# A change to a kernel

A Trainium2 kernel in raw Bass. Each change is traced through the code before it is run; then its result is given, and at the end why.

## The inputs

The reference program's inputs, by name, type and shape:

~~~text
x: float32 [100000, 128]
src: int32 [25000]
dst: int32 [25000]
edge_attr_3: float32 [25000, 3]
L0_gnn_W1: float32 [128, 128]
L0_gnn_att1: float32 [256]
L0_gnn_b1: float32 [128]
L0_gnn_W2: float32 [128, 128]
L0_gnn_att2: float32 [256]
L0_gnn_b2: float32 [128]
L0_gnn_prelu_a: float32 []
L1_gnn_W1: float32 [131, 128]
L1_gnn_b1: float32 [128]
L1_gnn_W2: float32 [128, 128]
L1_gnn_b2: float32 [128]
L1_gnn_gamma: float32 [128]
L1_gnn_beta: float32 [128]
~~~

## The kernel

This version passes the check below. Parts that the changes do not touch are left out, as marked.

~~~python
import concourse.bass as bass
import concourse.mybir as mybir
from contextlib import ExitStack
F32 = mybir.dt.float32
F16 = mybir.dt.float16
I32 = mybir.dt.int32
ALU = mybir.AluOpType
ACT = mybir.ActivationFunctionType
AX = mybir.AxisListType
P = 128
N = 100000
D = 128
E = 25000
T = 196
# ... lines 15 to 19 left out
LOW_BITS = 15
LOW = 2 ** LOW_BITS - 1
WIDE = 256
MERGED = 512
HALF = P // 2
ABSENT = EP
ROWS = EP + P
W = 132
EPS = 1e-5
LAST = P - 1
LEFT = E - LAST * T
HUGE = 1.0e38
PARTS = 2
PT = T // PARTS
DVE_END, POOL_END = 20, 50
G = 7
C = T // G
# ... lines 37 to 43 stand in the diff
    def __init__(self, n=0):
        self.n, self.base, self.start = n, 0, 0
    def next(self, by=1):
        self.n += by
        return self.base + self.n
    def loop(self, turn, each):
        self.start = self.base + self.n
        self.base, self.n = turn * each + self.start, 0
    def end(self, turns, each):
        assert self.n == each, (self.n, each)
        self.base, self.n = self.start + turns * each, 0
class Finished(Tally):
    def __init__(self, eng, sem, n=0):
        Tally.__init__(self, n)
        self.eng, self.sem = eng, sem
    def after(self, ins):
        ins.then_inc(self.sem, 1)
        self.eng.wait_ge(self.sem, self.next())
def over_chunks(eng, body, tallies=()):
    turns = C // 2 - 1
    with eng.Fori(0, turns, 1) as i:
        for tally, each in tallies:
            tally.loop(i, 2 * each)
        body(i * 2, 0, False)
        body(i * 2 + 1, 1, False)
    for tally, each in tallies:
        tally.end(turns, 2 * each)
    body(C - 2, 0, False)
    body(C - 1, 1, True)
def turns(eng, n, depth, body, tallies=(), unrolled=0):
    warm = depth + depth % 2
    def live(c):
        return [0 <= c - k < n for k in range(depth + 1)]
# ... lines 77 to 89 stand in the diff
    if not isinstance(value, int) or value > 0:
        eng.wait_ge(sem, value)
def squares(nc, fin, rows, less_mean, unused, total):
    for g, place in enumerate(unused):
        ins = nc.scalar.activation(place, rows[:, g, :], ACT.Square, bias=less_mean[:, g:g + 1],
                                   accum_out=total[:, g:g + 1])
    fin.after(ins)
def semaphore(nc, ctx, name):
    handle = nc.alloc_semaphore(name)
    ctx.callback(nc.clear_and_free_semaphores, [handle])
    return handle
def phase(nc):
    ctx = ExitStack()
    ctx.callback(nc.all_engine_barrier, sem_only=True)
    return ctx
def row(ap):
    return ap.rearrange("p a n -> p (a n)")
def program(nc, x, src, dst, edge_attr, w1, att1, b1, w2, att2, b2, prelu_a,
            m1, mb1, m2, mb2, gamma, beta, out):
    ctx = ExitStack()
    with ctx:
        def sb(name, shape, dt=F32):
            return ctx.enter_context(nc.sbuf_tensor(name, shape, dt))
        def dram(name, shape, dt=F32):
            return nc.dram_tensor(name, shape, dt, kind="Internal").ap()
        big = sb("big", [P, T + 1, W])
# ... lines 116 to 122 left out
        before = sb("before", [P, P])
# ... lines 124 to 133 left out
        rows_ = {n: sb("row_" + n, [P, D]) for n in ("b1", "b2", "mb2", "gamma", "beta", "wi1", "wj1", "wi2", "wj2")}
# ... lines 135 to 141 left out
        orders = {}
        for o in ("d", "s"):
            orders[o] = {n: sb(f"{o}_{n}", [P, T]) for n in
                         ("prev", "new", "same", "next", "runs", "tail", "fix", "start")}
            orders[o].update({n: sb(f"{o}_{n}", [P, P]) for n in ("from_before", "from_later", "sel_before", "sel_later")})
            orders[o].update({n: sb(f"{o}_{n}", [P, 1]) for n in ("has_new",)})
            orders[o]["extra"] = sb(f"{o}_extra", [P, W])
# ... lines 149 to 153 left out
        ai, aj, top, ex, coef = (sb(n, [P, T]) for n in ("ai", "aj", "top", "ex", "coef"))
# ... lines 155 to 171 left out
        B = dict(locals())
# ... lines 173 to 179 left out
def shifted_loads(eng, dest, source, sem):
    eng.dma_start(dest[0:1, 1:T], source[0:T - 1].rearrange("(p t) -> p t", p=1)).then_inc(sem, 16)
    eng.dma_start(dest[1:LAST, :], source[T - 1:LAST * T - 1].rearrange("(p t) -> p t", t=T)).then_inc(sem, 16)
    eng.dma_start(dest[LAST:P, 0:LEFT + 1], source[LAST * T - 1:E].rearrange("(p t) -> p t", p=1)).then_inc(sem, 16)
# ... lines 184 to 194 left out
class RowSort:
    def __init__(self, nc, ctx, B, name, banks, signs, work, ready, home, aside):
        self.nc, self.B, self.aside = nc, B, aside
        self.banks, self.signs, self.work, self.ready, self.home = banks, signs, work, ready, home
        self.shown, self.turned, self.homeward, self.back = (
            semaphore(nc, ctx, f"{name}_{n}") for n in ("shown", "turned", "homeward", "back"))
    def vector(self, dve, fin, source):
        v, at = self.nc.vector, 0
        fin.after(v.tensor_scalar(self.work[0][:, :], source, self.signs[:, 0:1], None, ALU.mult))
        for level in range(1, 9):
# ... lines 205 to 208 left out
            at = 1 - at
            distance = size // 4
            while distance >= 1:
                fin.after(exchange(v, *pairs_at(self.work[at][:, :], distance), *pairs_at(self.work[1 - at][:, :], distance)))
                at, distance = 1 - at, distance // 2
        for level in range(9, 16):
# ... lines 215 to 220 left out
            while distance > 1:
                fin.after(exchange(v, *taken, *pairs_at(self.work[at][:, :], distance)))
                taken, at, distance = pairs_at(self.work[at][:, :], distance // 2), 1 - at, distance // 2
# ... lines 224 to 227 left out
            while distance > 1:
                fin.after(exchange(v, *taken, *pairs_at(self.work[at][:, :], distance)))
                taken, at, distance = pairs_at(self.work[at][:, :], distance // 2), 1 - at, distance // 2
# ... lines 231 to 243 left out
class Carry:
    def __init__(self, nc, ctx, B, name, bank):
        self.nc, self.B, self.bank = nc, B, bank
        self.last_up, self.row_up, self.most_up, self.col_up = (
            semaphore(nc, ctx, f"{name}_{n}") for n in ("last", "row", "most", "col"))
# ... lines 249 to 263 left out
class Flags:
    def __init__(self, nc, ctx, B, o, diag):
        self.nc, self.B, self.o = nc, B, o
        self.own, self.cols_up, self.rows_up, self.sent, self.came = (
            semaphore(nc, ctx, f"{o}_f_{n}") for n in ("own", "cols", "rows", "sent", "came"))
        self.diag_f, self.diag_l = diag[:, 0:P], diag[:, P:2 * P]
        self.ones_t, self.spare, self.heads = B["top"], B["ex"], B["coef"]
    def vector(self, dve):
        nc, B, o = self.nc, self.B, self.o
        q, ps = B["orders"][o], B["ps"]
        key = B["dst_key"] if o == "d" else B["s_key"]
        first, last = key[:, 0:1], key[:, T - 1:T]
        fin = Finished(dve, self.own)
# ... lines 277 to 295 left out
        fin.after(nc.vector.scalar_tensor_tensor(out=self.heads[:, :], in0=key[:, :], scalar=-float(PAD_KEY),
                                                 in1=q["new"][:, :], op0=ALU.add, op1=ALU.mult))
        fin.after(nc.vector.tensor_scalar(target[:, :], self.heads[:, :], float(PAD_KEY), None, ALU.add))
    def tensor(self, pe):
        nc, B, ps = self.nc, self.B, self.B["ps"]
# ... lines 301 to 303 left out
        pe.wait_ge(self.own, 4)
        propagate_pe(pe, nc, B, self.o, self.spare, self.sent, self.came, 1)
class Weights:
    def __init__(self, nc, ctx, B, space, zeros):
        self.nc, self.B = nc, B
        self.att_bc = [space[0][:, n * P:n * P + P] for n in range(4)]
        self.wt = [space[1][:, n * P:n * P + P] for n in range(2)]
        self.junk, self.unused = (space[1][:, n * P:n * P + P] for n in (2, 3))
# ... lines 312 to 314 left out
        self.up, self.turned, self.copied, self.spread, self.rows_up, self.absent_row, self.stored = (
            semaphore(nc, ctx, "w_" + n) for n in ("up", "turned", "copied", "spread", "rows_up", "absent_row", "stored"))
    def load(self, sp):
        B = self.B
# ... lines 319 to 328 left out
    def store(self, sp):
        B = self.B
        sp.wait_ge(self.absent_row, 2)
        sp.dma_start(B["hidden"][EP:ROWS, :], self.hid_row[:, :]).then_inc(self.stored, 16)
        sp.dma_start(B["hidden_aj"][EP:ROWS, :], B["aj_absent"][:, :]).then_inc(self.stored, 16)
        sp.dma_start(B["mixed"][EP:ROWS, :], self.zero_row).then_inc(self.stored, 16)
        sp.dma_start(B["mixed_m"][EP:ROWS, :], self.zero_row).then_inc(self.stored, 16)
        sp.wait_ge(self.stored, 64)
    def vector(self, dve, fin):
        nc, B, rows_, ps = self.nc, self.B, self.B["rows_"], self.B["ps"]
# ... lines 339 to 350 left out
        fin.after(nc.vector.tensor_scalar(self.junk, rows_["beta"][:, :], 1.0 / D, 0.0, ALU.mult, ALU.add,
                                          accum_out=B["beta_mean"][:, :]))
        fin.after(nc.vector.tensor_scalar(self.junk, rows_["b1"][:, :], -1.0, 0.0, ALU.mult, ALU.max))
        fin.after(nc.vector.scalar_tensor_tensor(out=self.hid_row[:, 0:D], in0=self.junk, scalar=B["drop"][:, 0:1],
                                                 in1=rows_["b1"][:, :], op0=ALU.mult, op1=ALU.add))
# ... lines 356 to 358 left out
        nc.vector.scalar_tensor_tensor(
            out=self.unused, in0=self.hid_row[:, 0:D], scalar=1.0, in1=rows_["wi2"][:, :],
            op0=ALU.mult, op1=ALU.mult, accum_out=self.hid_row[:, D:D + 1]).then_inc(self.absent_row, 2)
    def tensor(self, pe):
        nc, B, ps = self.nc, self.B, self.B["ps"]
# ... lines 364 to 372 left out
def shifted_loads(eng, dest, source, sem):
    eng.dma_start(dest[0:1, 1:T], source[0:T - 1].rearrange("(p t) -> p t", p=1)).then_inc(sem, 16)
    eng.dma_start(dest[1:LAST, :], source[T - 1:LAST * T - 1].rearrange("(p t) -> p t", t=T)).then_inc(sem, 16)
    eng.dma_start(dest[LAST:P, 0:LEFT + 1], source[LAST * T - 1:E].rearrange("(p t) -> p t", p=1)).then_inc(sem, 16)
def loads(eng, dest, source, first, t, sem):
    rows, left = E // t, E % t
    eng.dma_start(dest[first:first + rows, :], source[0:rows * t].rearrange("(p t) -> p t", t=t)).then_inc(sem, 16)
    eng.dma_start(dest[first + rows:first + rows + 1, 0:left], source[rows * t:E].rearrange("(p t) -> p t", p=1))\
       .then_inc(sem, 16)
def indices(nc, B):
    with phase(nc) as ctx:
        def sb(name, shape, dt=F32):
            return ctx.enter_context(nc.sbuf_tensor(name, shape, dt))
        def sem(name):
            return semaphore(nc, ctx, "i_" + name)
# ... lines 388 to 405 left out
        filled, own, made, pool_own = (sem(n) for n in ("filled", "own", "made", "pool_own"))
# ... lines 407 to 412 left out
        big_in = [sem(f"big{n}") for n in range(4)]
# ... lines 414 to 501 left out
        def quarter(ap):
            return ap.rearrange("p (h n) -> p h n", n=P)
        @block.vector
        def _(dve):
# ... lines 506 to 555 left out
            first = quarter(fs[3][:, :])[:, :, 0:HALF]
# ... lines 557 to 561 left out
            at = 0
            for step in range(1, 16):
# ... lines 564 to 568 left out
                at = 1 - at
# ... lines 570 to 598 left out
            at = 1 - at
            for step in range(15, 0, -1):
                distance = HALF >> step if step < 7 else MERGED >> (step - 6)
                given = (sbuf_pairs(v, fin, ps[6], distance, fs[2][:, 0:WIDE]) if step == 6
                         else pairs_at(merge[at][:, :], distance))
                last = unswapped(step, *given, *pairs_at(merge[1 - at][:, :], distance))
                at = 1 - at
# ... lines 606 to 610 left out
            low, high = quarter(merge[at][:, :])[:, :, 0:HALF], quarter(merge[at][:, :])[:, :, HALF:P]
            to = quarter(merge[1 - at][:, :])[:, :, HALF:P][:, :, ::-1]
# ... lines 613 to 635 left out
            fin.after(v.tensor_copy(B["orders"]["d"]["prev"][:, :], prev_i[:, :]))
            fin.after(v.memset(B["orders"]["d"]["prev"][0:1, 0:1], -1.0))
# ... lines 638 to 662 left out
            pe.wait_ge(r_home, 1)
            for h in range(4):
                ins = t.transpose(ps[7][0:HALF, h * P:h * P + P], merge[0][:, h * P + HALF:h * P + P], ident[:, :])
            ins.then_inc(r_back, 1)
            src_carry.tensor(pe, scan_w, WIDE)
            by_edge.tensor(pe)
            weights.tensor(pe)
            d_flags.tensor(pe)
            s_flags.tensor(pe)
def gather_dst(nc, B):
    big, ai, aj, rows_ = B["big"], B["ai"], B["aj"], B["rows_"]
    with phase(nc) as ctx:
        def sem(n):
            return semaphore(nc, ctx, "gd_" + n)
        ring = ctx.enter_context(nc.sbuf_tensor("gd_ring", [P, RING, D], F32))
        junk = [B["tmp_all"][:, g * D:g * D + D] for g in range(G - 1)] + [B["top"][:, 0:D]]
# ... lines 679 to 699 stand in the diff
            for t in range(T):
# ... lines 701 to 707 stand in the diff
                                      in_offset=bass.IndirectOffsetOnAxis(ap=B["dst_gather"][:, t:t + 1], axis=0))\
# ... lines 709 to 726 stand in the diff
            bare.scalar(act)
        @block.tensor
        def _(pe):
            bare.tensor(pe)
        @block.sync
        def _(sp):
            for q in range(C):
                for g in range(G):
                    sp.wait_ge(ring_in[(q % 2) * G + g], 16 * (q // 2) + 16)
                sp.dma_start(table[:, q * G:q * G + G, :], ring[:, (q % 4) * G:(q % 4) * G + G, :])\
                  .then_inc(ring_out[q % 4], 16)
            for n in range(4):
                sp.wait_ge(ring_out[n], 16 * (C // 4))
            sp.wait_ge(packed, 1)
            sp.dma_start(B["record"].rearrange("(p t) c -> p t c", t=T), rec[:, :, :]).then_inc(stored, 16)
            sp.wait_ge(stored, 16)
def propagate(dve, nc, B, o, fin, values, out, spare, sent, came, turn):
    q = B["orders"][o]
# ... lines 745 to 748 left out
    fin.after(nc.vector.scalar_tensor_tensor(out=out[:, :], in0=q["runs"][:, :], scalar=B["ps"][turn][:, 0:1],
                                             in1=out[:, :], op0=ALU.mult, op1=ALU.add))
def propagate_pe(pe, nc, B, o, spare, sent, came, turn):
    pe.wait_ge(sent, turn)
    nc.tensor.matmul(B["ps"][turn][:, 0:1], B["orders"][o]["from_before"][:, :], spare[:, 0:1],
                     start=True, stop=True).then_inc(came, 1)
def edge_logits(dve, nc, B, fin, ai, aj, out, spare):
    fin.after(nc.vector.tensor_tensor(spare, ai, aj, ALU.add))
    fin.after(nc.vector.scalar_tensor_tensor(out=out, in0=spare, scalar=0.2, in1=spare, op0=ALU.mult, op1=ALU.max))
def running_sums(nc, B, o, scale, name, more=None):
    q, big = B["orders"][o], B["big"]
    dve_end, pool_end = (DVE_END, POOL_END) if more is None else (22, 22)
    with phase(nc) as ctx:
        def sem(n):
            return semaphore(nc, ctx, name + n)
        own, act_scaled, pool_scaled, summed, extra_up = (
            sem(n) for n in ("own", "act_scaled", "pool_scaled", "summed", "extra"))
        extra = more(ctx) if more is not None else None
        mask = ctx.enter_context(nc.sbuf_tensor(name + "mask", [P, PARTS, PT + 1], F32))
        block = ctx.enter_context(nc.Block())
        def scale_rows(v, part, first, last):
            a, b = part * PT + first, part * PT + last
            factor = scale[:, a:b].rearrange("p (t a) -> p t a", a=1).to_broadcast([P, b - a, D])
            return v.tensor_tensor(big[:, a:b, 0:D], big[:, a:b, 0:D], factor, ALU.mult)
        if scale is not None:
            @block.scalar
            def _(act):
                for part in reversed(range(PARTS)):
                    with act.Fori(0, (PT - pool_end) // 4, 1) as i:
                        for j in range(4):
                            at = bass.ds(i * 4 + part * PT + pool_end + j, 1)
                            nc.scalar.activation(row(big[:, at, 0:D]), row(big[:, at, 0:D]), ACT.Copy, scale=scale[:, at])\
                                .then_inc(act_scaled, 1)
            @block.gpsimd
            def _(gp):
                if extra is None:
                    for part in reversed(range(PARTS)):
                        scale_rows(nc.gpsimd, part, DVE_END, POOL_END).then_inc(pool_scaled, 1)
                if extra is not None:
                    extra.gather(gp)
        @block.vector
        def _(dve):
            fin = Finished(dve, own)
            nc.vector.memset(mask[:, :, PT], 0.0)
            fin.after(nc.vector.tensor_copy(mask[:, :, 0:PT], q["next"][:, :].rearrange("p (k t) -> p k t", t=PT)))
            for n, part in enumerate(reversed(range(PARTS))):
                if scale is not None:
                    fin.after(scale_rows(nc.vector, part, 0, dve_end))
                    dve.wait_ge(act_scaled, (n + 1) * (PT - pool_end))
                    if extra is None:
# ... lines 799 to 812 left out
def conv_rows(nc, B):
    big, aj = B["big"], B["aj"]
    with phase(nc) as ctx:
        def sem(n):
            return semaphore(nc, ctx, "e1_" + n)
        rows_in = [sem(f"rows{n}") for n in range(4)]
        aj_in = [sem(f"aj{n}") for n in range(4)]
        bare = BareRows(nc, ctx, B, "c1")
# ... lines 821 to 848 left out
def conv_edges(nc, B, layer):
    q, big, ps = B["orders"]["d"], B["big"], B["ps"]
    ai, aj, top, ex, tmp = B["ai"], B["aj"], B["top"], B["ex"], B["tmp"]
    if layer == 1:
        conv_rows(nc, B)
    with phase(nc) as ctx:
        def sem(n):
            return semaphore(nc, ctx, f"m{layer}_" + n)
        own, cols_up, rows_up, shifted, exp_up = (sem(n) for n in ("own", "cols", "rows", "shifted", "exp"))
# ... lines 858 to 908 left out
    with phase(nc) as ctx:
        fixed, stored = (semaphore(nc, ctx, n) for n in (f"w{layer}_fixed", f"w{layer}_stored"))
# ... lines 911 to 917 left out
        def _(dve):
            with dve.Fori(0, T // 14, 1) as i:
                for j in range(14):
                    t = i * 14 + j
                    nc.vector.scalar_tensor_tensor(
                        out=row(big[:, bass.ds(t, 1), 0:130]), in0=q["extra"][:, 0:130], scalar=q["fix"][:, bass.ds(t, 1)],
                        in1=row(big[:, bass.ds(t, 1), 0:130]), op0=ALU.mult, op1=ALU.add).then_inc(fixed, 1)
# ... lines 925 to 929 left out
        def _(sp):
            store_sums(sp, B, layer, stored, fixed)
            sp.wait_ge(stored, 16 * 7)
class Records:
    def __init__(self, nc, ctx, B, share):
        self.nc, self.B = nc, B
        self.first, self.n = sum(SHARES[:share]), SHARES[share]
        self.inn = [semaphore(nc, ctx, f"rec{share}_in{k}") for k in range(4)]
# ... lines 938 to 946 left out
    def arrived(self, eng):
        for k in range(4):
            eng.wait_ge(self.inn[k], 16 * len(range(k, self.n, 4)))
def store_sums(sp, B, layer, stored, fixed):
    table = B["sums"][layer].rearrange("(p t) d -> p t d", t=T)
    part = T // 7
    for c in range(7):
        sp.wait_ge(fixed, part * (c + 1))
        sp.dma_start(table[:, part * c:part * c + part, :], B["big"][:, part * c:part * c + part, :]).then_inc(stored, 16)
def conv_nodes(nc, B, layer):
    q, big, ps, tmp = B["orders"]["s"], B["big"], B["ps"], B["tmp"]
    ai, coef, top, ex = B["ai"], B["coef"], B["top"], B["ex"]
    with phase(nc) as ctx:
        def sem(n):
            return semaphore(nc, ctx, f"n{layer}_" + n)
        big_in = [sem(f"big{n}") for n in range(4)]
        bare = BareRows(nc, ctx, B, f"n{layer}")
# ... lines 964 to 986 left out
    with phase(nc) as ctx:
        def sem(n):
            return semaphore(nc, ctx, f"a{layer}_" + n)
        own, shifted, exp_up, sent, came = (sem(n) for n in ("own", "shifted", "exp", "sent", "came"))
        block = ctx.enter_context(nc.Block())
        @block.vector
        def _(dve):
# ... lines 994 to 997 left out
            nc.vector.tensor_tensor(tmp[1][:, :], ex[:, :], big[:, 0:T, 130], ALU.subtract).then_inc(shifted, 1)
# ... lines 999 to 1025 left out
def first_rows(nc, B):
    ps, rows_ = B["ps"], B["rows_"]
    with phase(nc) as ctx:
        def sem(n):
            return semaphore(nc, ctx, "h_" + n)
        def sb(n, shape):
            return ctx.enter_context(nc.sbuf_tensor("h_" + n, shape, F32))
        own, fixed, turned, copied, product, biased, active, dotted = (
            sem(n) for n in ("own", "fixed", "turned", "copied", "product", "biased", "active", "dotted"))
        stored = [sem(f"stored{n}") for n in range(2)]
# ... lines 1036 to 1042 left out
        junk = sb("junk", [P, 2 * G, D])
# ... lines 1044 to 1046 left out
        def _(dve):
# ... lines 1048 to 1050 left out
            def body(c, pair, slot, live):
                newest, second, third = live
                other = 1 - slot
                if newest:
                    wait(dve, turned, c - 1)
# ... lines 1056 to 1058 left out
                if third:
                    dve.wait_ge(active, c - 1)
                    dve.wait_ge(biased, c - 1)
                    wait(dve, stored[slot], (pair - 1) * 16)
                    wait(dve, kept, c - 2)
# ... lines 1064 to 1066 left out
                    for g in range(G):
                        at = bass.ds(c * G + (g - 2 * G), 1)
# ... lines 1069 to 1074 left out
                    ins.then_inc(dotted, 1)
                    dve.wait_ge(dotted, c - 1)
                    nc.vector.tensor_copy(B["ai2_s"][:, bass.ds(c * G - 2 * G, G)], hid[slot][:, :, D]).then_inc(kept, 1)
# ... lines 1078 to 1088 left out
        def _(pe):
            def body(c, pair, slot, live):
                if not live[0]:
                    return
                pe.wait_ge(fixed, c + 1)
                for g, o in enumerate(bank_rows(ps, 2 * slot)):
                    ins = nc.tensor.transpose(o, full[slot][:, g, 0:D], B["ident"][:, :])
                ins.then_inc(turned, 1)
                pe.wait_ge(copied, c + 1)
                wait(pe, biased, c - 1)
                for g, o in enumerate(bank_rows(ps, 4 + 2 * slot)):
                    ins = nc.tensor.matmul(o, flipped[slot][:, g * D:g * D + D], B["w1s"][:, :], start=True, stop=True)
                ins.then_inc(product, 1)
            turns(pe, C, 2, body)
        @block.scalar
        def _(act):
            def body(c, pair, slot, live):
                other = 1 - slot
                if live[0]:
                    act.wait_ge(turned, c + 1)
                    wait(act, product, c - 1)
                    nc.scalar.activation(flipped[slot][:, 0:4 * D], ps[2 * slot][:, 0:4 * D], ACT.Copy)
                    nc.scalar.activation(flipped[slot][:, 4 * D:G * D], ps[2 * slot + 1][:, 0:3 * D], ACT.Copy)\
                        .then_inc(copied, 1)
                if live[1]:
                    act.wait_ge(biased, c)
                    nc.scalar.activation(below[other][:, :, :], pre[other][:, :, :], ACT.Relu, scale=-1.0)\
                        .then_inc(active, 1)
            turns(act, C, 2, body)
        @block.sync
        def _(sp):
            table = B["hidden"][0:EP, :].rearrange("(p t) c -> p t c", t=T)
            def body(c, slot, last):
                sp.wait_ge(dotted, c + 1)
                sp.dma_start(table[:, bass.ds(c * G, G), :], hid[slot][:, :, :]).then_inc(stored[slot], 16)
# ... lines 1124 to 1126 left out
            for n in range(2):
                sp.wait_ge(stored[n], 16 * (C // 2))
def wide(ap, g):
    return ap.rearrange("p (a d) -> p a d", a=1).to_broadcast([ap.shape[0], g, D])
class BareRows:
    def __init__(self, nc, ctx, B, name, beside=None):
        self.nc, self.B, self.n, self.beside = nc, B, BARE_CHUNKS[name], beside
        order = list(BARE_CHUNKS)
        assert sum(BARE_CHUNKS.values()) == DC and self.n % 2 == 0
        self.first = sum(BARE_CHUNKS[k] for k in order[:order.index(name)])
        def sem(n):
            return semaphore(nc, ctx, f"z{name}_" + n)
        def sb(n, shape):
            return ctx.enter_context(nc.sbuf_tensor(f"z{name}_" + n, shape, F32))
        self.own, self.act_own, self.x_free, self.below_up, self.clipped, self.mean_up, self.var_up = (
            sem(n) for n in ("own", "act_own", "x_free", "below_up", "clipped", "mean_up", "var_up"))
        self.roots_up, self.roots_turned, self.roots_row, self.factor_up, self.u_up, self.u_var_up, self.done, self.spread_up = (
            sem(n) for n in ("roots_up", "roots_turned", "roots_row", "factor_up", "u_up", "u_var_up", "done", "spread_up"))
        self.x_in, self.stored = ([sem(f"{n}{k}") for k in range(2)] for n in ("x_in", "stored"))
        self.x, self.v, self.result = ([sb(f"{n}{k}", [DP, DG, D]) for k in range(2)] for n in ("x", "v", "result"))
        self.below = sb("below", [DP, DG, D])
        self.factor, self.unused = ([B["ps"][first + g // 4][0:DP, (g % 4) * D:(g % 4) * D + D] for g in range(DG)]
                                    for first in (0, 3))
        self.mean = [sb(f"mean{k}", [DP, DG]) for k in range(2)]
        self.sum, self.squares, self.u_sum, self.u_mean, self.u_squares, self.u_dev, self.u_inv = (
            sb(n, [DP, DG]) for n in ("sum", "squares", "u_sum", "u_mean", "u_squares", "u_dev", "u_inv"))
        self.dev, self.inv = sb("dev", [DP, 2, DG]), sb("inv", [DP, 4, 32])
        self.spread, self.inv_row = sb("spread", [P, DG, D]), sb("inv_row", [P, DP])
    def vector(self, dve):
        v, B = self.nc.vector, self.B
        fin = Finished(dve, self.own)
        b2, beta = B["rows_"]["b2"][0:DP, :], B["rows_"]["beta"][0:DP, :]
        v.memset(self.inv[:, :, :], 0.0)
        v.memset(self.spread[64:P, :, :], 0.0)
        for g in range(DG):
            v.tensor_scalar(self.spread[0:32, g, :], B["ones"][0:32, :], B["ident"][0:32, g:g + 1], None, ALU.mult)
            ins = v.tensor_scalar(self.spread[32:64, g, :], B["rows_"]["gamma"][32:64, :], B["ident"][32:64, 32 + g:33 + g],
                                  None, ALU.mult)
        ins.then_inc(self.spread_up, 1)
        dve.wait_ge(self.spread_up, 1)
# ... lines 1167 to 1174 stand in the diff
            if middle:
                dve.wait_ge(self.var_up, c - 1)
                v.reciprocal(self.inv[:, 0:2, 0:DG], self.dev[:, :, :]).then_inc(self.roots_up, 1)
            if new:
                dve.wait_ge(self.clipped, c)
                dve.wait_ge(self.x_free, c)
                for g in range(DG):
                    ins = v.scalar_tensor_tensor(out=self.v[other][:, g, :], in0=self.below[:, g, :],
                                                 scalar=B["drop"][0:DP, 0:1], in1=self.v[other][:, g, :],
                                                 op0=ALU.mult, op1=ALU.add, accum_out=self.sum[:, g:g + 1])
# ... lines 1185 to 1190 stand in the diff
            if old:
                dve.wait_ge(self.u_var_up, c - 2)
                fin.after(v.reciprocal(self.u_inv[:, :], self.u_dev[:, :]))
                result = self.result[other]
                for g in range(DG):
                    ins = v.tensor_scalar(result[:, g, :], result[:, g, :], self.u_mean[:, g:g + 1],
                                          self.u_inv[:, g:g + 1], ALU.add, ALU.mult)
                ins.then_inc(self.done, 1)
            if middle:
                dve.wait_ge(self.factor_up, c - 1)
                if old:
                    dve.wait_ge(self.done, c - 2)
                wait(dve, self.stored[slot], (pair - 1) * 16)
                u = self.result[slot]
                for g in range(DG):
                    ins = v.scalar_tensor_tensor(out=u[:, g, :], in0=self.v[slot][:, g, :], scalar=self.mean[slot][:, g:g + 1],
                                                 in1=self.factor[g], op0=ALU.add, op1=ALU.mult,
                                                 accum_out=self.u_sum[:, g:g + 1])
# ... lines 1209 to 1213 left out
    def scalar(self, act):
        a, B = self.nc.scalar, self.B
        fin = Finished(act, self.act_own)
        eps, eps_sq = B["eps"][0:DP, 0:1], B["eps_sq"][0:DP, 0:1]
        def body(c, pair, slot, live):
            ahead, new, middle, old = live
            other = 1 - slot
            if middle:
                act.wait_ge(self.roots_turned, c - 1)
                a.activation(self.inv_row[:, :], B["ps"][6][:, 0:DP], ACT.Copy).then_inc(self.roots_row, 1)
            if new:
                act.wait_ge(self.mean_up, c)
                if self.beside is not None and (not isinstance(c, int) or c + 1 < self.n):
                    act.wait_ge(self.x_free, c)
                    self.load(act, c + 1, other)
                squares(self.nc, fin, self.v[other], self.mean[other], self.unused, self.squares)
                a.activation(self.dev[:, 0, :], self.squares[:, :], ACT.Sqrt, bias=eps, scale=1.0 / D)
                a.activation(self.dev[:, 1, :], self.squares[:, :], ACT.Sqrt, bias=eps_sq, scale=(1.0 + EPS) / D)\
                    .then_inc(self.var_up, 1)
                act.wait_ge(self.var_up, c)
            if ahead:
                act.wait_ge(self.below_up, c + 1)
                a.activation(self.below[:, :, :], self.below[:, :, :], ACT.Relu, scale=-1.0).then_inc(self.clipped, 1)
            if middle:
                act.wait_ge(self.u_up, c - 1)
                if old and self.beside is not None:
                    self.store(act, c - 3, other)
                squares(self.nc, fin, self.result[slot], self.u_mean, self.unused, self.u_squares)
                a.activation(self.u_dev[:, :], self.u_squares[:, :], ACT.Sqrt, bias=eps, scale=1.0 / D)\
                    .then_inc(self.u_var_up, 1)
            elif old and self.beside is not None:
                self.store(act, c - 3, other)
        if self.beside is not None:
# ... lines 1247 to 1249 left out
        if self.beside is not None:
            for slot in range(2):
                act.wait_ge(self.stored[slot], 16 * (self.n // 2))
    def at(self, table, c):
        rows = DP * DG
        flat = table[self.first * rows:(self.first + self.n) * rows, :].rearrange("(c p g) d -> c p g d", p=DP, g=DG)
        return flat[bass.ds(c, 1), :, :, :].rearrange("c p g d -> (c p) g d")
    def load(self, eng, c, slot):
        eng.dma_start(self.x[slot][:, :, :], self.at(self.B["x"], c)).then_inc(self.x_in[slot], 16)
    def store(self, eng, c, slot):
        eng.wait_ge(self.done, c + 1)
        eng.dma_start(self.at(self.B["out"], c), self.result[slot][:, :, :]).then_inc(self.stored[slot], 16)
    def tensor(self, pe):
        t, ps = self.nc.tensor, self.B["ps"]
        pe.wait_ge(self.spread_up, 1)
        def body(c, pair, slot, live):
            if not live[2]:
                return
            pe.wait_ge(self.roots_up, c - 1)
            t.transpose(ps[6][:, 0:DP], self.inv[:, :, :].rearrange("p k g -> p (k g)"), self.B["ident"][0:DP, 0:DP])\
             .then_inc(self.roots_turned, 1)
            pe.wait_ge(self.roots_row, c - 1)
            for bank in range(3):
                first, last = bank * 4, min(bank * 4 + 4, DG)
                ins = t.matmul(ps[bank][0:DP, 0:(last - first) * D], self.inv_row[:, :],
                               self.spread[:, first:last, :].rearrange("p g d -> p (g d)"), start=True, stop=True)
            ins.then_inc(self.factor_up, 1)
        turns(pe, self.n, 3, body)
    def sync(self, sp):
# ... lines 1279 to 1296 left out
        for slot in range(2):
            sp.wait_ge(self.stored[slot], 16 * (self.n // 2))
def second_rows(nc, B):
    ps, rows_ = B["ps"], B["rows_"]
    with phase(nc) as ctx:
        def sem(n):
            return semaphore(nc, ctx, "g_" + n)
        def sb(n, shape):
            return ctx.enter_context(nc.sbuf_tensor("g_" + n, shape, F32))
        own, act_own, fixed, turned, copied, product, biased, added, clipped, mean_up, var_up, roots_up = (
            sem(n) for n in ("own", "act_own", "fixed", "turned", "copied", "product", "biased", "added", "clipped",
                             "mean_up", "var_up", "roots_up"))
        y_up, y_turned, y_copied, y_product, m_up, factor_up, u_up, u_var_up, done, z_free = (
# ... lines 1310 to 1325 left out
        def _(dve):
# ... lines 1327 to 1331 left out
            def body(c, pair, slot, live):
# ... lines 1333 to 1350 left out
                if third:
                    fin.after(vec.reciprocal(inv[:, :, :], dev[:, :, :]))
                    dve.sem_inc(roots_up, 1)
                    wait(dve, y_stored[slot], (pair - 1) * 16)
                    wait(dve, y_turned, c - 2)
# ... lines 1356 to 1359 left out
                if newest:
                    wait(dve, turned, c - 1)
# ... lines 1362 to 1364 left out
                if oldest:
# ... lines 1366 to 1370 left out
                    ins.then_inc(done, 1)
                if second:
                    dve.wait_ge(clipped, c)
                    dve.wait_ge(added, c * 2)
                    for g in range(G):
                        ins = vec.scalar_tensor_tensor(out=v[other][:, g, :], in0=pre[:, g, :], scalar=B["drop"][:, 0:1],
                                                       in1=v[other][:, g, :], op0=ALU.mult, op1=ALU.add,
                                                       accum_out=total[:, g:g + 1])
# ... lines 1379 to 1381 left out
                if third:
                    dve.wait_ge(factor_up, c - 1)
                    wait(dve, z_free, c - 3)
                    if oldest:
                        dve.wait_ge(done, c - 2)
# ... lines 1387 to 1396 left out
        def _(pe):
            def body(c, pair, slot, live):
                newest, second, third, oldest = live
                if third:
                    pe.wait_ge(y_up, c - 1)
                    wait(pe, y_copied, c - 2)
                    for g, o in enumerate(bank_rows(ps, 4)):
                        ins = nc.tensor.transpose(o, ys[slot][:, g, :], B["ident"][:, :])
                    ins.then_inc(y_turned, 1)
                if newest:
                    pe.wait_ge(fixed, c + 1)
                    wait(pe, copied, c)
                    for g, o in enumerate(bank_rows(ps, 0)):
                        ins = nc.tensor.transpose(o, full[slot][:, g, 0:D], B["ident"][:, :])
                    ins.then_inc(turned, 1)
                    pe.wait_ge(copied, c + 1)
                    wait(pe, biased, c)
                    for g, o in enumerate(bank_rows(ps, 2)):
                        ins = nc.tensor.matmul(o, flipped[:, g * D:g * D + D], B["w2s"][:, :], start=True, stop=True)
                    ins.then_inc(product, 1)
                if third:
                    pe.wait_ge(y_copied, c - 1)
                    wait(pe, m_up, c - 2)
                    for g, o in enumerate(bank_rows(ps, 6)):
                        ins = nc.tensor.matmul(o, y_flipped[:, g * D:g * D + D], B["m1s"][:, :], start=True, stop=True)
                    ins.then_inc(y_product, 1)
            turns(pe, C, 3, body)
        def copy_flipped(dest, first, sem_up):
            nc.scalar.activation(dest[:, 0:4 * D], ps[first][:, 0:4 * D], ACT.Copy)
            nc.scalar.activation(dest[:, 4 * D:G * D], ps[first + 1][:, 0:3 * D], ACT.Copy).then_inc(sem_up, 1)
        @block.scalar
        def _(act):
            fin = Finished(act, act_own)
            def body(c, pair, slot, live):
                newest, second, third, oldest = live
                if second:
                    act.wait_ge(added, c * 2)
                    nc.scalar.activation(pre[:, :, :], pre[:, :, :], ACT.Relu, scale=-1.0).then_inc(clipped, 1)
                if third:
                    act.wait_ge(roots_up, c - 1)
                    for g in range(G):
                        ins = nc.scalar.activation(factor[:, g, :], rows_["gamma"][:, :], ACT.Identity,
                                                   bias=inv[:, 0, g:g + 1], scale=inv[:, 1, g:g + 1])
                    ins.then_inc(factor_up, 1)
                    act.wait_ge(y_turned, c - 1)
                    wait(act, y_product, c - 2)
                    copy_flipped(y_flipped, 4, y_copied)
                if newest:
                    act.wait_ge(turned, c + 1)
                    wait(act, product, c)
                    copy_flipped(flipped, 0, copied)
                if second:
                    act.wait_ge(mean_up, c)
                    squares(nc, fin, v[1 - slot], mean[1 - slot], [pre[:, g, :] for g in range(G)], sq)
                    nc.scalar.activation(dev[:, 0, :], sq[:, :], ACT.Sqrt, bias=B["eps"][:, 0:1], scale=1.0 / D)
                    nc.scalar.activation(dev[:, 1, :], sq[:, :], ACT.Sqrt, bias=B["eps_sq"][:, 0:1],
                                         scale=(1.0 + EPS) / D).then_inc(var_up, 1)
                if third:
                    act.wait_ge(u_up, c - 1)
                    squares(nc, fin, result[slot], u_mean, [factor[:, g, :] for g in range(G)], u_sq)
                    nc.scalar.activation(u_dev[:, :], u_sq[:, :], ACT.Sqrt, bias=B["eps"][:, 0:1], scale=1.0 / D)\
                        .then_inc(u_var_up, 1)
                    act.wait_ge(y_product, c - 1)
                    wait(act, m_stored, (c - 2) * 16)
                    copy_flipped(ms, 6, m_up)
            turns(act, C, 3, body, [(fin, 2)])
        @block.sync
        def _(sp):
# ... lines 1465 to 1473 left out
            def at(table, c):
                return table.rearrange("(p t) d -> p t d", t=T)[:, bass.ds(c * G, G), :]
            def body(c, slot, last):
                sp.wait_ge(y_up, c + 1)
                sp.dma_start(at(B["mixed"][0:EP, :], c), ys[slot][:, :, :]).then_inc(y_stored[slot], 16)
                sp.wait_ge(m_up, c + 1)
                sp.dma_start(at(B["mixed_m"][0:EP, :], c), ms[:, :].rearrange("p (g d) -> p g d", d=D)).then_inc(m_stored, 16)
            over_chunks(sp, body)
            sp.wait_ge(attr_in, 16 * (2 + 2 * G))
            for n in range(2):
                sp.wait_ge(y_stored[n], 16 * (C // 2))
            sp.wait_ge(m_stored, 16 * C)
        @block.gpsimd
        def _(gp):
            def gather(c):
                for g in range(G):
                    wait(gp, x_in[g], 16 * c)
# ... lines 1491 to 1494 left out
            for c in range(C + 3):
                if c < C:
                    wait(gp, added, 2 * c - 2)
# ... lines 1498 to 1503 left out
def scatter_chunk(gp, B, name, result, done, scattered, c):
    gp.wait_ge(done, c + 1)
    for g in range(G):
        t = c * G + g
        gp.indirect_dma_start(out=B["out"], out_offset=bass.IndirectOffsetOnAxis(ap=B[name][:, t:t + 1], axis=0),
                              in_=result[c % 2][:, g, :], in_offset=None, bounds_check=N - 1, oob_is_err=False)\
# ... lines 1510 to 1514 left out
def edge_network(nc, B):
    ps, rows_, big = B["ps"], B["rows_"], B["big"]
    with phase(nc) as ctx:
        def sem(n):
            return semaphore(nc, ctx, "u_" + n)
        def sb(n, shape):
            return ctx.enter_context(nc.sbuf_tensor("u_" + n, shape, F32))
        own, act_own, cleared, sliced, turned, copied, product, summed = (
            sem(n) for n in ("own", "act_own", "cleared", "sliced", "turned", "copied", "product", "summed"))
        big_in = [sem(f"big{n}") for n in range(G)]
# ... lines 1525 to 1544 left out
        def _(sp):
            table = B["x_dst"].rearrange("(p t) d -> p t d", t=T)
            def rows_of(c, pair, slot, live):
                new, _, old = live
                if new:
                    wait(sp, x_free, c - 1)
# ... lines 1551 to 1608 left out
            def body(c, slot, last):
                pe.wait_ge(sliced, c + 1)
                nc.tensor.transpose(ps[slot][0:4 * G, 0:P], piece[slot][:, :], B["ident"][:, :]).then_inc(turned, 1)
                pe.wait_ge(copied, c + 1)
                for n, wd in ((0, 4 * D), (1, 3 * D)):
                    ins = nc.tensor.matmul(ps[2 + 2 * slot + n][:, 0:wd], flipped[slot][:, :],
                                           B["edge_w"][:, n * 4 * D:n * 4 * D + wd], start=True, stop=True)
                ins.then_inc(product, 1)
# ... lines 1617 to 1620 left out
            def body(c, pair, slot, live):
                new, last = live
                if new:
                    act.wait_ge(turned, c + 2)
                    nc.scalar.activation(flipped[slot][:, :], ps[slot][0:4 * G, 0:P], ACT.Copy).then_inc(copied, 1)
                    act.wait_ge(below_up, c + 1)
                    nc.scalar.activation(below[:, :, :], below[:, :, :], ACT.Relu, scale=-1.0).then_inc(clipped, 1)
                if last:
                    act.wait_ge(summed, c)
                    act.wait_ge(cleared, 1)
                    rows = big[:, bass.ds(c * G - G, G), 0:D]
                    nc.scalar.activation(rows, rows, ACT.Gelu)
                if new:
                    act.wait_ge(mean_up, c + 1)
                    act.wait_ge(cleared, 1)
                    squares(nc, fin, ys[slot], mean, bank_rows(ps, 6), sq)
                    nc.scalar.activation(dev[:, :], sq[:, :], ACT.Sqrt, bias=B["eps"][:, 0:1], scale=1.0 / D).then_inc(var_up, 1)
            turns(act, C, 1, body, [(fin, 1)])
    running_sums(nc, B, "d", None, "su_")
    with phase(nc) as ctx:
        def sem(n):
            return semaphore(nc, ctx, "v_" + n)
        def sb(n, shape):
            return ctx.enter_context(nc.sbuf_tensor("v_" + n, shape, F32))
        own, act_own, fixed, turned, copied, product, counted, mean_up, var_up, roots_up, factor_up, u_up, u_var_up = (
            sem(n) for n in ("own", "act_own", "fixed", "turned", "copied", "product", "counted", "mean_up", "var_up",
                             "roots_up", "factor_up", "u_up", "u_var_up"))
        done, y_free, z_free, alone_in, alone_free = (
            sem(n) for n in ("done", "y_free", "z_free", "alone_in", "alone_free"))
# ... lines 1650 to 1660 left out
        def _(dve):
            fin, vec = Finished(dve, own), nc.vector
            fin.after(vec.tensor_scalar(B["absent"][:, :], B["dst_start_i"][:, :], float(ABSENT), None, ALU.is_equal))
            def body(c, pair, slot, live):
# ... lines 1665 to 1669 left out
                if second:
# ... lines 1671 to 1686 left out
                    for g in range(G):
                        ins = vec.scalar_tensor_tensor(out=z[other][:, g, :], in0=z[other][:, g, :], scalar=1.0,
                                                       in1=ys[other][:, g, :], op0=ALU.mult, op1=ALU.add,
                                                       accum_out=total[:, g:g + 1])
# ... lines 1691 to 1706 left out
                if third:
# ... lines 1708 to 1714 left out
                    for g in range(G):
                        ins = vec.scalar_tensor_tensor(out=result[slot][:, g, :], in0=result[slot][:, g, :], scalar=1.0,
                                                       in1=y_beta[slot][:, g, :], op0=ALU.mult, op1=ALU.add,
                                                       accum_out=u_total[:, g:g + 1])
# ... lines 1719 to 1725 left out
            def body(c, slot, last):
                pe.wait_ge(fixed, c + 1)
                for g, o in enumerate(bank_rows(ps, 0)):
                    ins = nc.tensor.transpose(o, full[slot][:, g, 0:D], B["ident"][:, :])
                ins.then_inc(turned, 1)
                pe.wait_ge(copied, c + 1)
                pe.wait_ge(counted, c)
                for g, o in enumerate(bank_rows(ps, 2)):
                    ins = nc.tensor.matmul(o, flipped[:, g * D:g * D + D], B["m2s"][:, :], start=True, stop=True)
                ins.then_inc(product, 1)
# ... lines 1736 to 1739 left out
            def body(c, pair, slot, live):
                newest, second, third, oldest = live
                if third:
                    act.wait_ge(roots_up, c - 1)
                    for g in range(G):
                        ins = nc.scalar.activation(factor[g], rows_["gamma"][:, :], ACT.Copy, scale=inv[:, g:g + 1])
                    ins.then_inc(factor_up, 1)
                if second:
                    act.wait_ge(mean_up, c)
                    squares(nc, fin, z[1 - slot], mean[1 - slot], unused, sq)
                    nc.scalar.activation(dev[:, :], sq[:, :], ACT.Sqrt, bias=B["eps"][:, 0:1], scale=1.0 / D)\
                        .then_inc(var_up, 1)
                if newest:
                    act.wait_ge(turned, c + 1)
                    wait(act, product, c)
                    nc.scalar.activation(flipped[:, 0:4 * D], ps[0][:, 0:4 * D], ACT.Copy)
                    nc.scalar.activation(flipped[:, 4 * D:G * D], ps[1][:, 0:3 * D], ACT.Copy).then_inc(copied, 1)
                if third:
                    act.wait_ge(u_up, c - 1)
                    squares(nc, fin, result[slot], u_mean, unused, u_sq)
                    nc.scalar.activation(u_dev[:, :], u_sq[:, :], ACT.Sqrt, bias=B["eps"][:, 0:1], scale=1.0 / D)\
                        .then_inc(u_var_up, 1)
# ... lines 1762 to 1808 left out
~~~

## The check

Each version is built for the chip and then run in the instruction-level simulator with its race detector on. The run must end, and the outputs must be finite and agree with the reference within bounds. A version can fail by a data race, a semaphore race, a deadlock, NaN or inf, wrong values, a read of memory that it has not written, or a refusal by the build. The simulator fills memory that was never written with NaN and refuses most reads of bytes that still belong to an earlier tile.

## Change 1, to the kernel above

~~~diff
--- before.py
+++ after.py
@@ -37,7 +37,7 @@
 DP = 125
 DG = 10
 DC = N // (DP * DG)
-BARE_CHUNKS = {"g": 14, "n0": 18, "c1": 32, "n1": 16}
+BARE_CHUNKS = {"g": 6, "n0": 20, "c1": 36, "n1": 18}
 RING = 4 * G
 SHARES = (24, 126, 46)
 class Tally:
@@ -77,13 +77,14 @@
     for c in range(warm):
         body(c, c // 2, c % 2, live(c))
     pairs = (n - warm) // 2 - unrolled
-    with eng.Fori(0, pairs, 1) as i:
+    if pairs > 0:
+        with eng.Fori(0, pairs, 1) as i:
+            for tally, each in tallies:
+                tally.loop(i, 2 * each)
+            for slot in range(2):
+                body(i * 2 + (warm + slot), i + warm // 2, slot, [True] * (depth + 1))
         for tally, each in tallies:
-            tally.loop(i, 2 * each)
-        for slot in range(2):
-            body(i * 2 + (warm + slot), i + warm // 2, slot, [True] * (depth + 1))
-    for tally, each in tallies:
-        tally.end(pairs, 2 * each)
+            tally.end(pairs, 2 * each)
     for c in range(n - 2 * unrolled, n + depth):
         body(c, c // 2, c % 2, live(c))
 def wait(eng, sem, value):
@@ -679,21 +680,33 @@
         rec = B["back"]
         ring_in = [sem(f"in{n}") for n in range(2 * G)]
         ring_out = [sem(f"out{n}") for n in range(4)]
-        own, dotted, packed, stored = (sem(n) for n in ("own", "dotted", "packed", "stored"))
+        dotted, packed, stored = (sem(n) for n in ("dotted", "packed", "stored"))
         table = B["x_dst"].rearrange("(p t) d -> p t d", t=T)
-        def aj_dots(dve, c, slot):
-            wait(dve, dotted, c * 2)
-            for half in range(2):
+        def dots(dve, c, half):
+            wait(dve, dotted, c * 8 + half * 4)
+            for quarter in range(2):
+                done = c * 8 + half * 4 + quarter * 2
+                first = c * 4 * G + half * 2 * G + quarter * G
                 for g in range(G):
-                    dve.wait_ge(ring_in[half * G + g], c * 16 + 16)
-                    at = slot * 2 * G + half * G + g
-                    ins = nc.vector.scalar_tensor_tensor(out=junk[g], in0=ring[:, at, :], scalar=1.0,
-                                                         in1=rows_["wj1"][:, :], op0=ALU.mult, op1=ALU.mult,
-                                                         accum_out=aj[:, bass.ds(c * 2 * G + half * G + g, 1)])
+                    dve.wait_ge(ring_in[quarter * G + g], (c * 2 + half) * 16 + 16)
+                    ins = nc.vector.scalar_tensor_tensor(
+                        out=junk[g], in0=ring[:, half * 2 * G + quarter * G + g, :], scalar=1.0, in1=rows_["wj1"][:, :],
+                        op0=ALU.mult, op1=ALU.mult, accum_out=aj[:, bass.ds(first + g, 1)])
                 ins.then_inc(dotted, 1)
-                if half == 0:
-                    dve.wait_ge(dotted, c * 2 + 1)
-        bare = BareRows(nc, ctx, B, "g", aj_dots)
+                dve.wait_ge(dotted, done + 1)
+                for g in range(G):
+                    at = bass.ds(first + g, 1)
+                    ins = nc.vector.scalar_tensor_tensor(out=junk[g], in0=row(big[:, at, 0:D]), scalar=1.0,
+                                                         in1=rows_["wi1"][:, :], op0=ALU.mult, op1=ALU.mult,
+                                                         accum_out=ai[:, at])
+                ins.then_inc(dotted, 1)
+                if quarter == 0:
+                    dve.wait_ge(dotted, done + 2)
+            if isinstance(c, int) and c == T // (4 * G) - 1 and half == 1:
+                dve.wait_ge(dotted, 4 * C // 2)
+                nc.vector.tensor_copy(rec[:, :, 0], B["orders"]["d"]["start"][:, :])
+                nc.vector.tensor_copy(rec[:, :, 1], ai[:, :]).then_inc(packed, 1)
+        bare = BareRows(nc, ctx, B, "g", dots)
         block = ctx.enter_context(nc.Block())
         @block.gpsimd
         def _(gp):
@@ -701,7 +714,7 @@
                 group, half = t // G, (t // G) % 2
                 if t % G == 0 and group >= 4:
                     gp.wait_ge(ring_out[group % 4], 16 * (group // 4))
-                    gp.wait_ge(dotted, group - 3)
+                    gp.wait_ge(dotted, 2 * (group - 4) + 1)
                 if group >= 2:
                     gp.wait_ge(ring_in[half * G + t % G], 16 * (group // 2))
                 gp.indirect_dma_start(out=ring[:, t % RING, :], out_offset=None, in_=B["x"],
@@ -709,18 +722,6 @@
                   .then_inc(ring_in[half * G + t % G], 16)
         @block.vector
         def _(dve):
-            fin = Finished(dve, own)
-            with dve.Fori(0, C, 1) as i:
-                fin.loop(i, 1)
-                for g in range(G):
-                    at = bass.ds(i * G + g, 1)
-                    ins = nc.vector.scalar_tensor_tensor(out=junk[g], in0=row(big[:, at, 0:D]), scalar=1.0,
-                                                         in1=rows_["wi1"][:, :], op0=ALU.mult, op1=ALU.mult,
-                                                         accum_out=ai[:, at])
-                fin.after(ins)
-            fin.end(C, 1)
-            nc.vector.tensor_copy(rec[:, :, 0], B["orders"]["d"]["start"][:, :])
-            nc.vector.tensor_copy(rec[:, :, 1], ai[:, :]).then_inc(packed, 1)
             bare.vector(dve)
         @block.scalar
         def _(act):
@@ -1167,8 +1168,9 @@
         def body(c, pair, slot, live):
             ahead, new, middle, old = live
             other = 1 - slot
-            if ahead and self.beside is not None:
-                self.beside(dve, c, slot)
+            besides = self.beside is not None and (ahead or (isinstance(c, int) and c == self.n))
+            if besides:
+                self.beside(dve, c, 0)
             if new:
                 v.scalar_tensor_tensor(out=self.v[other][:, :, :], in0=self.x[other][:, :, :], scalar=2.0, in1=wide(b2, DG),
                                        op0=ALU.mult, op1=ALU.add).then_inc(self.x_free, 1)
@@ -1185,6 +1187,8 @@
                 fin.after(ins)
                 v.tensor_scalar(self.mean[other][:, :], self.sum[:, :], -1.0 / D, None, ALU.mult).then_inc(self.mean_up, 1)
                 dve.wait_ge(self.mean_up, c)
+            if besides:
+                self.beside(dve, c, 1)
             if ahead:
                 dve.wait_ge(self.x_in[slot], pair * 16 + 16)
                 v.tensor_tensor(self.below[:, :, :], self.x[slot][:, :, :], wide(b2, DG), ALU.add).then_inc(self.below_up, 1)
~~~

### Trace

1. The diff, hunk by hunk.
 - `BARE_CHUNKS` becomes 6, 20, 36, 18. It sets `self.n` and `self.first` in `BareRows`, so the rows of `x` and `out` that each phase handles.
 - `turns` runs its `Fori` and its `tally` calls only when `pairs > 0`.
 - In `gather_dst` the semaphore `own` goes, and `aj_dots` becomes `dots`. It touches `ring`, `junk`, `aj`, `ai`, `big`, `rec`, `ring_in`, `dotted`, `packed`.
 - The gpsimd gather waits on `dotted` at `2 * (group - 4) + 1`.
 - The separate DVE loop for `ai` and the two copies into `rec` go; the copies move into `dots`.
 - `BareRows.vector` calls `self.beside` twice per body, and also at `c == self.n`.

2. Chunk shares. DP * DG = 1250, so DC = 100000 / 1250 = 80. The new sum is 6 + 20 + 36 + 18 = 80 and every share is even, so the assertion holds. `first` becomes 0, 6, 26, 62. The row ranges stay disjoint and cover all 80 chunks. `stored` ends at 16 * (n // 2) per slot, with n // 2 chunks on each parity: 3, 10, 18 and 9.

3. `turns` for n = 6, depth 3. `warm` is 4, so c = 0..3 are unrolled. With `unrolled=0`, `pairs` is 1, the loop body has c = 4 and 5, and the tail is `range(6, 9)`. With `unrolled=1`, `pairs` is 0, the loop is skipped and the tail is `range(4, 9)`. Both visit 0..8 once each. Does skipping `tally.end` harm the count? `loop` moves the running count into `start`, and `end` restores it; with neither called, `base + n` simply continues, so `fin.after` waits for consecutive values. For the other shares the pairs are positive: 8, 16 and 7 at `unrolled=0`.
 The `turns` calls for DVE and ACT, and so any `unrolled` they pass, are in lines left out. A value of 2 would give c = 2 and 3 twice, but nothing printed points to it. The ACT test `not isinstance(c, int) or c + 1 < self.n` suits a tail of one pair: there c = 5 is an int and the load is skipped. That chunk count works with the new guard.

4. How often `beside` runs. `ahead` holds for c = 0..5. For c = 6, the tail passes an int, so `c == self.n` holds; the body runs there because the tail reaches n + 2. A looped c is either an expression with `ahead` True, or an int below 6. So there are 7 values of c, two halves and two quarters: 28 groups = C. The copying condition is `c == T // (4 * G) - 1` = 196 // 28 - 1 = 6 with `half == 1`, the very last call, and c is an int there. For `beside is None`, `besides` is False and neither call is made. The arguments `(dve, c, 0)` fit `dots(dve, c, half)`.

5. Indices. Group q = 4c + 2*half + quarter. Gpsimd writes ring slots (q % 4) * 7 + g; `dots` reads `half * 2 * G + quarter * G + g`, the same number. The semaphore is `ring_in[(q % 2) * G + g]`, here `quarter * G + g`. The value is 16 * (q // 2) + 16, here `(c * 2 + half) * 16 + 16`.
 - c = 0, half 0, quarter 0: slots 0..6, value 16, columns 0..6.
 - c = 3, half 1, quarter 0: q = 14, slots 14..20, value 16 * 7 + 16 = 128, columns 84 + 14 = 98..104.
 - c = 6, half 1, quarter 1: q = 27, slots 21..27, value 13 * 16 + 16 = 224, columns 168 + 14 + 7 = 189..195.
 All 196 columns of `aj` and `ai` are written once, and none reaches T.

6. `dotted`. Each quarter adds two: after `aj`, then after `ai`. Before group q the count is 2q, and `done` = 8c + 4*half + 2*quarter = 2q. The `aj` group raises it to 2q + 1, waited at `done + 1`; the `ai` group raises it to 2q + 2. Quarter 0 waits `done + 2`; quarter 1 leaves that to the next half, whose entry is `wait(dve, dotted, c * 8 + half * 4)`. For c = 0, half 1 that is 4, exactly two groups. At c = 0, half 0 it is 0 and `wait` skips it, with no earlier junk write in the phase to protect. Across c: c = 1, half 0 waits 8, after four groups. The final wait `4 * C // 2` is 56 = 2 * 28.

7. Are the shared `junk` tiles rewritten without order? `aj` and `ai` both write `junk[0..6]`. Each set of seven uses different entries, and between sets stands one of the waits of step 6. The incrementing instruction is the seventh of its set on DVE, a queue that the Trainium skill (PSUM page) calls strict FIFO. Between the halves, the bare-row instructions printed write neither `tmp_all` nor `top`. Closed by the `dotted` waits.

8. Does gpsimd overwrite a ring slot still being read? Group q >= 4 reuses the slots of q - 4. Its DVE reader is the `aj` set of q - 4, which brings `dotted` to 2(q - 4) + 1, the value now waited for. For q = 4 that is 1, for q = 15 it is 23, for q = 27 it is 47. The `ai` set reads `big`, so it need not be included. The other reader, the DMA to `x_dst`, is covered by `ring_out[group % 4]` at 16 * (group // 4), unchanged.

9. Semaphore races. `dotted` has one incrementing engine, and each new set is issued only after a wait on the count before it. `ring_in` has one DMA in flight per semaphore, since gpsimd waits `16 * (group // 2)` before reuse; the DMA page's warning about two DMAs sharing a semaphore is therefore respected. The removed `own` was used in this phase only by the removed `fin`; `BareRows` has its own.

10. The moved reads. The `ai` sets read `big` and `rows_["wi1"]`, which the removed loop read at the head of the same phase with no wait. Their producers therefore precede the phase. The printed writers here are the gather into `ring`, DMAs to `x_dst` and the record, the bare rows, and the sets and copies in `dots`; none writes `big`. Reading later stays safe until the closing barrier of `phase`.
 `rec` takes `start` and `ai` after `dotted` 56, so every `ai` accumulator has landed. `packed` rises on the second copy, and sync waits `packed` 1 before storing `rec`. The first copy precedes it on the same FIFO queue, and the increment fires on completion.

11. Deadlock. DVE waits on gathers. The gather of q waits on the store and `aj` set of q - 4, and the store waits only on the gather. In `dots` no wait names ACT or PE. The bare rows wait on ACT and PE, neither of which waits on `ring_in`, `ring_out` or `packed`; with `beside` set, ACT does the loads and stores itself. Sync reaches `packed` after all 28 stores, which no longer depend on anything later than `dotted` 47. At c = 6 the second `dots` call follows `mean_up` of c = 6, which DVE itself raises. No cycle forms.

12. Bare-row order. With half 1 placed after the `mean_up` wait, `below` is still written after the accumulation over it for the previous chunk has finished, through `fin.after(ins)` and `mean_up`. `x_free` is still raised before ACT reloads `x[other]`. Inserting instructions here moves no wait away from its access.

13. Operands. Both sets are `scalar_tensor_tensor` with SBUF fp32 inputs over all partitions and one-column accumulators, the forms used before. Indices are affine in c and go through `bass.ds`; only `ring` uses a plain int index. No tile grows, so no space question arises.

14. Weighing. The riskiest new access is the gather into `ring` after the looser-looking wait, since a group now counts twice; `gp.wait_ge(dotted, 2 * (group - 4) + 1)` names exactly the `aj` set that reads those slots. The count of 28 groups, the tail call at c = 6 and the final 56 agree. What remains is the left-out `unrolled` argument, which the new guard appears made for. The forecast is that the version passes.

Verdict before the run: it passes the check (chance of passing: 88 in 100).

### Result

The version passed the check. It also gave the right result on a Trainium2 chip.

## Why change 1 passed

A near version deadlocked:

~~~text
DeadlockException: Deadlock detected!
simulate(): machine quiescent with 49 timeline(s) still parked — deadlock:
  core 0 I-4108: parked on SemWait { wait: SyncWait { sync_type: semaphore, id: 118, ant_name: Some("gd_dotted"), wait_mode: sem_ge_imm, wait_value: Some(56), wait_reg: None }, receive_overhead_ns: 7 }
  core 0 I-4416: parked on SemWait { wait: SyncWait { sync_type: semaphore, id: 129, ant_name: Some("zg_roots_turned"), wait_mode: sem_ge_imm, wait_value: Some(5), wait_reg: None }, receive_overhead_ns: 8 }
[cut]
~~~

From that version to this one:

~~~diff
--- before.py
+++ after.py
@@ -703,5 +703,5 @@
                 if quarter == 0:
                     dve.wait_ge(dotted, done + 2)
-            if isinstance(c, int) and c == T // (4 * G) - 1:
+            if isinstance(c, int) and c == T // (4 * G) - 1 and half == 1:
                 dve.wait_ge(dotted, 4 * C // 2)
                 nc.vector.tensor_copy(rec[:, :, 0], B["orders"]["d"]["start"][:, :])
~~~

The count on `dotted` was the easiest thing to break. Each quarter adds two, so after the call with c = 6 and half 0 the total is 2 * 26 = 52. Only half 1 of c = 6 brings it to 2 * 28 = 56, the value of `dve.wait_ge(dotted, 4 * C // 2)` with C = 28. The phrase `and half == 1` places that wait after the last increment.

The near version lacked the phrase. It reached the wait in the half 0 call, where DVE itself still had the last four increments to issue, so 56 could never come. The message shows this: I-4108 is parked on `gd_dotted` at 56.

I-4416, parked on `zg_roots_turned` at 5, is likely the scalar engine at c = 6, at `act.wait_ge(self.roots_turned, c - 1)`. It needs the tensor engine's transpose, which needs `roots_up` 5, and DVE raises that in the `middle` block only after the half 0 call. So it looks like a consequence, not a second cause.

The rule comes from the code and the message: an engine must not wait for a value that its own later instructions have still to produce. In this version every earlier `dotted` wait also names a count already issued, and gpsimd's last one is 2 * 23 + 1 = 47.

The trace in hindsight. The forecast was right. Step 6 decided it: two increments per quarter, 28 groups, a final wait of 56. Step 4 added that the copies stand in "the very last call", which is exactly what the near version got wrong. Step 11 checked the cycle through ACT and PE.

Step 3 rested on the left-out `unrolled` argument. The result settles that the calls cover the chunks, since the run ended with right values.

To carry over. When a loop's closing work moves into a helper that is called several times per trip, check that its guard picks the last call, by comparing the semaphore value it waits for with the increments already issued on that engine at that call.
